# A change to a kernel

A Trainium2 kernel in raw Bass. Each change is traced through the code before it is run; then its result is given, and at the end why.

## The inputs

From the reference program:

~~~python
kernel_name = 'mk_decoder_preln_d4_seqx_r4_610c40'
~~~

The reference program's inputs, by name, type and shape:

~~~text
x: float32 [8, 256, 256]
ctx_1024: float32 [8, 256, 256]
mask_Bx1xSxS2_ik0: int32 [8, 1, 256, 256]
mask_Bx1xS2_ik0: int32 [8, 1, 256]
mask_BxS2_bk1: bool [8, 256]
L0_attn_in_proj_w: float32 [4864, 256]
L0_attn_in_proj_b: float32 [4864]
L0_attn_conv_w: float32 [2304, 4]
L0_attn_dt_bias: float32 [32]
L0_attn_A_log: float32 [32]
L0_attn_L: float32 [32, 15]
L0_attn_D: float32 [32]
L0_attn_norm_w: float32 [2048]
L0_attn_out_proj_w: float32 [256, 2048]
L0_attn_out_proj_b: float32 [256]
L0_xattn_Wq: float32 [256, 256]
L0_xattn_bq: float32 [256]
L0_xattn_Wk: float32 [256, 256]
L0_xattn_bk: float32 [256]
L0_xattn_Wv: float32 [256, 256]
L0_xattn_bv: float32 [256]
L0_xattn_Wo: float32 [256, 256]
L0_xattn_bo: float32 [256]
L0_ffn_gate_w: float32 [8, 256]
L0_ffn_gate_b: float32 [8]
L0_ffn_w1: float32 [8, 256, 256]
L0_ffn_b1: float32 [8, 256]
L0_ffn_w3: float32 [8, 256, 256]
L0_ffn_b3: float32 [8, 256]
L0_ffn_w2: float32 [8, 256, 256]
L0_ffn_b2: float32 [8, 256]
L0_ffn_ws1: float32 [512, 256]
L0_ffn_bs1: float32 [512]
L0_ffn_ws3: float32 [512, 256]
L0_ffn_bs3: float32 [512]
L0_ffn_ws2: float32 [256, 512]
L0_ffn_bs2: float32 [256]
L1_attn_Wq: float32 [256, 256]
L1_attn_Wk: float32 [256, 256]
L1_attn_Wv: float32 [256, 256]
L1_attn_Wo: float32 [256, 256]
L1_attn_bo: float32 [256]
L1_attn_w: float32 [16]
L1_attn_v: float32 [16]
L1_xattn_Wv: float32 [256, 256]
L1_xattn_Wk: float32 [256, 256]
L1_xattn_Wq: float32 [256, 256]
L1_xattn_Wo: float32 [256, 256]
L1_xattn_bo: float32 [256]
L1_ffn_w_gate: float32 [768, 256]
L1_ffn_w_up: float32 [768, 256]
L1_ffn_w_down: float32 [256, 768]
L2_attn_A: float32 [64]
L2_attn_B: float32 [64, 256]
L2_attn_C: float32 [256, 64]
L2_attn_D: float32 [256]
L2_attn_log_dt: float32 [256]
L2_ffn_switch_w: float32 [256, 8]
L2_ffn_switch_b: float32 [8]
L2_ffn_w1: float32 [8, 256, 1024]
L2_ffn_b1: float32 [8, 1024]
L2_ffn_w2: float32 [8, 1024, 256]
L2_ffn_b2: float32 [8, 256]
L3_attn_Wq: float32 [256, 256]
L3_attn_bq: float32 [256]
L3_attn_Wk: float32 [256, 256]
L3_attn_bk: float32 [256]
L3_attn_Wv: float32 [256, 256]
L3_attn_bv: float32 [256]
L3_attn_gamma: float32 [256]
L3_attn_beta: float32 [256]
L3_xattn_Wq: float32 [256, 512]
L3_xattn_Wkv: float32 [256, 1024]
L3_xattn_Wo: float32 [512, 256]
L3_xattn_ln_x_g: float32 [256]
L3_xattn_ln_x_b: float32 [256]
L3_xattn_ln_l_g: float32 [256]
L3_xattn_ln_l_b: float32 [256]
L3_xattn_ln_o_g: float32 [256]
L3_xattn_ln_o_b: float32 [256]
L3_ffn_gate_w: float32 [8, 256]
L3_ffn_we_gate: float32 [8, 256, 256]
L3_ffn_we_up: float32 [8, 256, 256]
L3_ffn_we_down: float32 [8, 256, 256]
L3_ffn_ws_gate: float32 [512, 256]
L3_ffn_ws_up: float32 [512, 256]
L3_ffn_ws_down: float32 [256, 512]
~~~

## The kernel

This version passes the check below. Parts that the changes do not touch are left out, as marked.

~~~python
from contextlib import ExitStack
import math
import numpy as np
import concourse.bass as bass
from concourse import mybir
P = 128
B, T, D = 8, 256, 256
N = B * T
NT = N // P
KD = D // P
TB = T // P
BLK = 512
NBLK = N // BLK
F32 = mybir.dt.float32
I32 = mybir.dt.int32
# ... lines 16 to 21 left out
ROWS = 8
# ... lines 23 to 39 left out
        self.filled, self.emptied, self.bufs = sig(name + "_filled"), sig(name + "_emptied"), bufs
# ... lines 41 to 52 left out
    def empty(self, ins):
        ins.then_inc(self.emptied, 1)
# ... lines 55 to 57 left out
    def link(self, ins):
        self.n += 1
        ins.then_inc(self.sem, 1)
        self.eng.wait_ge(self.sem, self.n)
class Core:
    def __init__(self, nc, ctx, dram):
        self.nc, self.dram = nc, dram
        sb = lambda name, shape, dt=F32: ctx.enter_context(nc.sbuf_tensor(name, shape, dt))
# ... lines 66 to 68 left out
        self.xT = sb("x_feat", [P, KD, N])
        self.ident = sb("ident", [P, P])
# ... lines 71 to 77 left out
        self.banks = [ctx.enter_context(nc.psum_tensor(f"bank{i}", [P, BLK], F32)) for i in range(8)]
# ... lines 79 to 81 left out
        nc, sig = self.nc, Signals(self.nc, tag)
# ... lines 83 to 98 left out
    sig = Signals(nc, tag)
# ... lines 100 to 119 left out
    sig = Signals(nc, tag)
    with ExitStack() as stack:
        sb = c.tiles(stack, tag)
        stats = sb("stats", [P, NT, 6])
        mv = sb("mv", [P, NT, 2])
        rstd = sb("rstd", [P, NT, 3])
# ... lines 126 to 194 left out
def routed(c, tag, top, F, gated, biases, renorm=False, capacity=None, shared=0, context=None):
    nc, w = c.nc, c.dram
    R, M, KINDS, SM = 8, F // P, 1 + gated, shared // P
# ... lines 198 to 202 left out
    with ExitStack() as stack:
        sb = c.tiles(stack, tag)
        xn = sb("xn", [P, top, NT, W1])
        row_ids, spare_ids = sb("row_ids", [P, top, NT]), sb("spare_ids", [P, S])
        stats, mv, rstd = sb("stats", [P, NT, 6]), sb("mv", [P, NT, 2]), sb("rstd", [P, NT, 3])
        gate, gate_b = sb("gate", [P, KD, R]), sb("gate_b", [P, R])
        iota, less64 = sb("iota", [P, S]), sb("less64", [P, R])
        tri, tri16 = sb("tri", [P, 2, P]), sb("tri16", [P, 2, P], BF16)
        ones = sb("ones", [P, R])
        prob, tmp, spot = sb("prob", [P, NT, R]), sb("tmp", [P, NT, R]), sb("spot", [P, NT, R])
        onehot = [sb(f"onehot{k}", [P, NT, R]) for k in range(top)]
        taken = sb("taken", [P, NT + 1, R], BF16)
        best, wsum = sb("best", [P, top, NT]), sb("wsum", [P, NT])
        n_tiles, upto, before = sb("n_tiles", [P, R]), sb("upto", [P, R]), sb("before", [P, R])
# ... lines 217 to 248 left out
        sig = Signals(nc, tag)
# ... lines 250 to 254 left out
        EARLY, MID, LATE = ([0, 1], [2], [3]) if shared else ([], [], [])
        FIRST = len(EARLY) * SM * KINDS
# ... lines 257 to 647 left out
                    v.tensor_copy(taken[:, 0:NT, :], onehot[0][:]).then_inc(sig("taken"), 1)
                else:
                    v.tensor_tensor(taken[:, 0:NT, :], onehot[0][:], onehot[1][:], ALU.add).then_inc(sig("taken"), 1)
# ... lines 651 to 765 left out
def softmax_attention(c, tag, H, rows, MQ, KT, DV, kind, scale, norm=None):
    nc, w = c.nc, c.dram
    NK, C = KT * P, H * DV
# ... lines 769 to 772 left out
    KC = C // P
    G = P // (rows * twins)
# ... lines 775 to 780 left out
    W = sum(nk for _, _, nk in items[0][1])
    PER_ROW = n // G
    LA, NP, NPT, NSB, RLAG = (2, 12, 8, 8, 4) if twins == 2 else (2, 6, 4, 4, 3)
    total, steps = ROWS * n, ROWS * n // G
# ... lines 785 to 799 left out
        sb = c.tiles(stack, tag)
# ... lines 801 to 810 left out
        bias = [sb(f"bias{i}", [P, TB if kind == "pairs" else 1, NK]) for i in range(2)]
# ... lines 812 to 895 left out
        sig = Signals(nc, tag)
# ... lines 897 to 1145 left out
                            vec.tensor_scalar(b_[:], m_[:], 0.0, -1e20 * scale, ALU.is_equal, ALU.mult).then_inc(sig("bias"), 1)
# ... lines 1147 to 1150 left out
                            vec.tensor_scalar(b_[:, :, 0:T], b_[:, :, 0:T], 3e38, None, ALU.mult).then_inc(sig("bias"), 1)
# ... lines 1152 to 1191 left out
                    def reciprocal(g):
                        r, i = divmod(g, n)
                        dve.wait_ge(sig("exp"), S * (g + 1))
                        rs = rsum[r % 2][:, i, :]
                        vec.reciprocal(rs, rs).then_inc(sig("reciprocal"), 1)
# ... lines 1197 to 1278 left out
        sb = c.tiles(stack, "L2x")
        xb, cb, v = ([sb(f"{n}{i}", [P, TB, D]) for i in range(k)] for n, k in (("xb", 3), ("cb", 2), ("v", 3)))
        mask = [sb(f"mask{i}", [P, T], I32) for i in range(2)]
        bias = [sb(f"bias{i}", [P, T]) for i in range(2)]
# ... lines 1283 to 1285 left out
        sig = Signals(nc, "L2x")
# ... lines 1287 to 1367 left out
                            vec.tensor_scalar(bias[r % 2][:], mask[r % 2][:], -1e9, None, ALU.mult).then_inc(sig("bias"), 1)
# ... lines 1369 to 1387 left out
        sb = c.tiles(stack, "L3xn")
# ... lines 1389 to 1392 left out
def layer1_ffn(c):
    nc, w = c.nc, c.dram
    I = 768
    MI = I // P
# ... lines 1397 to 1402 left out
        sb = c.tiles(stack, "L1f")
# ... lines 1404 to 1415 left out
        def scale_of(ch, vec, t, factor=None):
# ... lines 1417 to 1428 left out
        def clip(ch, vec, a, low=True):
# ... lines 1430 to 1432 left out
        sig = Signals(nc, "L1f")
# ... lines 1434 to 1630 left out
def layer2_attn(c):
    nc, w = c.nc, c.dram
    L, S = 64, 64
# ... lines 1634 to 1637 left out
    with ExitStack() as stack:
        sb = c.tiles(stack, "L2a")
# ... lines 1640 to 1642 left out
        with ExitStack() as inner:
# ... lines 1644 to 1646 left out
            power, ones = sw("power", [P, L]), sw("ones", [P, P])
# ... lines 1648 to 1699 left out
        sig = Signals(nc, "L2a")
        with nc.Block() as block:
# ... lines 1702 to 1732 left out
            def _(dve):
# ... lines 1734 to 1742 left out
                def join(k):
# ... lines 1744 to 1746 left out
                    for q in range(2):
                        rows = slice(4 * q, 4 * q + 4)
# ... lines 1749 to 1751 left out
                    for q in range(2):
                        rows = slice(4 * q, 4 * q + 4)
# ... lines 1754 to 1769 left out
def layer3_attn(c):
    nc, w = c.nc, c.dram
    H, DH = 16, 16
    SHIFT = 0.21
    with ExitStack() as stack:
        sb = c.tiles(stack, "L3a")
# ... lines 1776 to 1779 left out
        ones, diag = sb("ones", [P, P]), sb("blockdiag", [P, P])
# ... lines 1781 to 1790 left out
        sig = Signals(nc, "L3a")
        with nc.Block() as block:
            qk_banks, v_bank, sum_bank, turned_bank, kv_bank, out_bank = c.banks[0:2], c.banks[2], c.banks[3], c.banks[4], c.banks[5], c.banks[6]
            @block.tensor
            def _(pe):
# ... lines 1796 to 1822 left out
                def gather(r):
                    qk, rot, v = qk_r[r % 2], rot_r[r % 2], v_r[r % 2]
# ... lines 1825 to 1877 left out
            def _(dve):
                ch = Chain(dve, sig("dve_chain"))
                vec = nc.vector
                def rotate(r):
                    qk, rot, tmp = qk_r[r % 2], rot_r[r % 2], tmp_r[r % 2]
# ... lines 1883 to 1892 left out
                def normaliser(r):
                    qk, tmp, z = qk_r[r % 2], tmp_r[r % 2], z_r[r % 2]
# ... lines 1895 to 1907 left out
                def residual(r):
                    res, z, stats, mv, rstd = res_r[r % 2], z_r[r % 2], stats_r[r % 2], mv_r[r % 2], rstd_r[r % 2]
# ... lines 1910 to 1922 left out
                def finish(r):
                    res, mv, rstd = res_r[r % 2], mv_r[r % 2], rstd_r[r % 2]
# ... lines 1925 to 1946 left out
def layer0_xattn(c):
    nc, w = c.nc, c.dram
    H, DH, G = 16, 16, 4
    STEPS = H // G
    with ExitStack() as stack:
        sb = c.tiles(stack, "L0x")
# ... lines 1953 to 1956 left out
        ones, twin = sb("ones", [P, P]), sb("twin", [P, 2])
# ... lines 1958 to 1964 left out
        att = [sb(f"att{i}", [P, 3 * P]) for i in range(2 * G)]
# ... lines 1966 to 1971 left out
        sig = Signals(nc, "L0x_z")
# ... lines 1973 to 1983 left out
        sig = Signals(nc, "L0x")
        with nc.Fori(0, B // ROWS) as turn:
            with nc.Block() as block:
# ... lines 1987 to 1993 left out
                def _(pe):
# ... lines 1995 to 2009 left out
                    def prefix(r):
                        pe.wait_ge(sig("k"), r + 1)
                        bank = d_ring.claim(pe)
                        tri, k_ = causal[:, 0:P], k[r % 2]
# ... lines 2014 to 2105 left out
                def _(pool):
                    tt = nc.gpsimd.tensor_tensor
                    def keys(r):
# ... lines 2109 to 2118 left out
                def _(dve):
# ... lines 2120 to 2128 left out
                    def keys(r):
# ... lines 2130 to 2132 left out
                    def divide(r):
                        dve.wait_ge(sig("inverse"), KD * (r + 1))
                        dve.wait_ge(sig("weighted"), STEPS * (r + 1))
                        for t in range(TB):
                            ts = slice(t * P, (t + 1) * P)
# ... lines 2138 to 2148 left out
                    def add(r):
# ... lines 2150 to 2153 left out
                        dve.wait_ge(d_ring.emptied, d_ring.n_out)
# ... lines 2155 to 2183 left out
def layer0_attn(c):
    nc, w = c.nc, c.dram
    H, HD, DI, KC = 32, 64, 2048, 4
    MH = H * 16 // P
    MX = 18
    NPX, NPH = MX // 2, H // 2
# ... lines 2190 to 2211 stand in the diff
            keys.append(("O", (s - 6) // GRP, 0))
        if a % GRP == 3 and 0 <= s + 1 < PAIRS:
            keys.append(("E", s + 1, 0))
            keys += [("Z", s + 1, 0), ("Z", s + 3, 0)]
        return keys
    steps = range(FIRST, LAST)
# ... lines 2218 to 2222 left out
    with ExitStack() as stack:
        sb = c.tiles(stack, "L0a")
        wd = sb("wd", [P, 2, KD, MH * P])
        wout = sb("wout", [P, DI // P, D])
        norm = sb("norm", [P, DI // P])
        bz, bx, bd = sb("bz", [P, DI // P]), sb("bx", [P, MX]), sb("bd", [P, 2, MH])
        conv = sb("conv", [P, MX, KC])
# ... lines 2230 to 2243 stand in the diff
        xc = [sb(f"xc{i}", [P, 2, KC - 1 + T]) for i in range(3)]
        xf = [sb(f"xf{i}", [P, 2, T]) for i in range(4)]
        bc = sb("bc", [P, 2, T])
        pre, sp = sb("pre", [P, 2, MH, T]), sb("sp", [P, 2, MH, T])
        gcT = sb("gcT", [P, MH, T])
# ... lines 2249 to 2255 stand in the diff
        ex = [sb(f"ex{i}", [P, 2, T]) for i in range(3)]
        xs = [sb(f"xs{i}", [P, TB, T]) for i in range(2)]
# ... lines 2258 to 2261 left out
        ss = sb("ss", [P, TB, 4])
        stats, mv, rstd = sb("stats", [P, NT, 6]), sb("mv", [P, NT, 2]), sb("rstd", [P, NT, 3])
        normed = lambda n, j: xs[j // 2][:, j % 2, :] if n == 3 else (yzT if n == 1 else zT)[:, j, :]
        sig = Signals(nc, "L0a")
        with nc.Block() as block:
            rv = Ring(sig, "rv", c.banks[0:2])
# ... lines 2268 to 2272 left out
            def taken(eng, key):
                eng.wait_ge(emptied_by(key), n_emptied[key])
# ... lines 2275 to 2278 left out
            def _(sync):
                sync.dma_start(c.x[:, 0:4, :], c.dram["x"][:, 0:4, :]).then_inc(sig("x_first"), 16)
                for s in steps:
                    for what, rho, n in items_at(s):
                        if what == "X":
                            q = chunk(rho, n)
                            if q >= 3:
                                sync.wait_ge(sig("misc"), index[("X", *divmod(q - 3, NPX))] + 1)
                            sync.dma_start(wx[q % 3][:], w["L0a_wx"][:, :, n * 2 * P:(n + 1) * 2 * P]).then_inc(sig(f"wx{q % 3}"), 16)
# ... lines 2288 to 2294 stand in the diff
                            sync.dma_start(to, come_from).then_inc(sig("late_consts"), 16)
                    if s == FIRST + 9:
                        sync.dma_start(wout[:], w["L0a_wout"]).then_inc(sig("wout"), 16)
                    if s % GRP == 3 and 0 <= s + 1 < PAIRS:
# ... lines 2299 to 2302 left out
                        sync.dma_start(wz[b % 2][:], w["L0a_wz"][:, :, i * P:(i + GRP) * P]).then_inc(sig(f"wz{b % 2}"), 16)
                sync.wait_ge(sig("valued"), PAIRS - NPH)
# ... lines 2305 to 2307 left out
            def _(pe):
# ... lines 2309 to 2316 left out
                def turn_x(n, k):
                    bank = claim(("N", n, k))
                    if n == 0 and k == 0:
                        pe.wait_ge(sig("ident"), 16)
                    pe.wait_ge(sig("normed"), n + 1)
                    for j in range(4):
                        last = tp(bank[:, j * P:(j + 1) * P], normed(n, j)[:, k * P:(k + 1) * P], c.ident[:])
# ... lines 2324 to 2331 stand in the diff
                            last = mm(bank[:, j * T:(j + 1) * T], wx[q % 3][:, k, j * P:(j + 1) * P], x(k), start=(k == 0), stop=(k == KD - 1))
                    last.then_inc(sig("misc"), 1)
# ... lines 2334 to 2339 stand in the diff
                        for k in range(KD):
                            last = mm(bank[:, j * T:(j + 1) * T], wd[:, i, k, (m + j) * P:(m + j + 1) * P], x(k), start=(k == 0), stop=(k == KD - 1))
# ... lines 2342 to 2349 left out
                def inner(rho, _):
# ... lines 2351 to 2354 left out
                def turn_rows(what, rho, t):
                    bank = claim((what, rho, t))
                    pe.wait_ge(sig("direct" if what == "TU" else "offset"), rho + 1)
# ... lines 2358 to 2369 left out
                def output(q, _):
                    bank = claim(("O", q, 0))
                    pe.wait_ge(sig("yz"), GRP * (q + 1))
                    if q == 0:
                        pe.wait_ge(sig("wout_scaled"), 1)
# ... lines 2375 to 2380 left out
                def squares(r, _):
                    bank = claim(("SS", r, 0))
                    pe.wait_ge(sig("summed"), (NPH // 2 - 1) * (r + 1))
# ... lines 2384 to 2387 left out
                def picks(g):
                    r, i = divmod(g, NPH)
                    if i == 0:
                        pe.wait_ge(sig("R"), r + 1)
                    two = [None, None]
                    for j in range(2):
                        for d in range(2):
                            if j == 0:
                                two[d] = rv.claim(pe)
                            h = 2 * (i + d) + j
                            rows = slice(h % 8 // 2 * 32, h % 8 // 2 * 32 + 32)
                            last = mm(two[d][:, j * T:(j + 1) * T], pick[rows, j, :], R[r % 2][rows, h // 8, :], start=True, stop=True)
# ... lines 2400 to 2406 stand in the diff
                    bank, (r, i) = claim(("E", g, 0)), divmod(g, NPH)
                    pe.wait_ge(sig("far_scales"), 2 * (r + 1))
                    for d in range(GRP):
# ... lines 2410 to 2417 left out
                def values(g):
# ... lines 2419 to 2424 left out
                    pe.wait_ge(sig("att"), g + 1)
# ... lines 2426 to 2428 left out
                    for t in range(TB):
                        ts = slice(t * P, (t + 1) * P)
# ... lines 2431 to 2436 left out
                for s in steps:
# ... lines 2438 to 2441 left out
                    if s == -2:
                        pe.wait_ge(sig("late_consts"), 16 * len(late_consts))
# ... lines 2444 to 2451 left out
            def _(act):
                a = nc.scalar.activation
                def empty(ins, key):
                    ins.then_inc(emptied_by(key), 1)
# ... lines 2456 to 2473 left out
                def far_scales(rho):
                    act.wait_ge(sig("nb"), rho + 1)
                    a(R8[rho % 2][:], R8[rho % 2][:], ACT.Exp).then_inc(sig("far_scales"), 1)
                    a(source_w[rho % 2][:], nb[rho % 2][:, 0, :], ACT.Exp).then_inc(sig("far_scales"), 1)
                def decays(rho, n):
                    key = ("D", rho, n)
                    bank = turned_out(act, key)
                    if n == 0 and rho:
                        act.wait_ge(sig("R"), rho)
# ... lines 2483 to 2487 left out
                    for j in range(2):
                        last = a(pre[:, i, m + j, :], bank[:, j * T:(j + 1) * T], ACT.Identity, bias=bd[:, i, m + j:m + j + 1],
                                 scale=lcol[:, m + j:m + j + 1] if i == 0 else 1.0)
                    empty(last, key)
                def take_x_turned(n, k):
                    key = ("N", n, k)
                    bank = turned_out(act, key)
# ... lines 2495 to 2501 stand in the diff
                    if q >= 3:
# ... lines 2503 to 2506 left out
                def first_tap(rho, p):
# ... lines 2508 to 2515 left out
                    for j in range(2):
                        a(xf[q % 4][:, j, :], xc[q % 3][:, j, 0:T], ACT.Copy, scale=conv[:, 2 * p + j, 0:1]).then_inc(sig("tap"), 1)
                def silu(rho, p):
# ... lines 2519 to 2522 left out
                    a((bc if p == 0 else xf[q % 4])[:], xf[q % 4][:], ACT.Silu).then_inc(sig("silu"), 1)
                def take_x(rho, p):
                    key = ("XT", rho, p)
                    bank = turned_out(act, key)
                    if p == 1 and rho >= 2:
                        act.wait_ge(sig("valued"), NPH * (rho - 1))
                    empty(a(xt[rho % 2][:, :, (p - 1) * T:p * T], bank[:].rearrange("p (t e) -> p t e", t=TB), ACT.Copy), key)
# ... lines 2530 to 2538 left out
                def square(g):
                    r, k = g // NPH, g % NPH // 2
                    act.wait_ge(sig("yz"), g + 2)
                    if k == 0 and r:
                        turned_out(act, ("SS", r - 1, 0))
                    n = (NPH // 2 - 1) * r + k
                    if k and n >= 3:
# ... lines 2546 to 2551 stand in the diff
                spreads(1, slice(0, 4))
                act.wait_ge(sig("first_consts"), 16 * len(first_consts))
                act.wait_ge(sig("pads"), 3)
                for s in steps:
                    rho, at = s // NPH + 1, s % NPH
# ... lines 2557 to 2571 stand in the diff
                                decays(rho, n)
# ... lines 2573 to 2615 stand in the diff
                def add_squares(g):
                    r, k = g // NPH, g % NPH // 2
                    pool.wait_ge(sig("squared"), g // 2 + 1)
                    if k:
                        n = (NPH // 2 - 1) * r + k
# ... lines 2621 to 2632 stand in the diff
            def _(dve):
# ... lines 2634 to 2636 left out
                def empty(ins, key):
                    ins.then_inc(emptied_by(key), 1)
                by_head = lambda a: a.rearrange("p t (h d) -> p t h d", d=HD)
                def variance(ts):
# ... lines 2641 to 2643 left out
                    for t in ts:
                        last = vec.bn_aggr(mv[:, t, :], stats[:, t, :])
# ... lines 2646 to 2655 stand in the diff
                        last = vec.tensor_scalar(normed(n, j), c.x[:, t, :], mv[:, t, 0:1], rstd[:, t, 2:3], ALU.subtract, ALU.mult)
                    last.then_inc(sig("normed"), 1)
                def values(n):
# ... lines 2659 to 2666 left out
                    vec.tensor_tensor(by_head(xs[n % 2][:]), by_head(xt[r % 2][:, :, (p - 1) * T:p * T]),
                       coef[r % 2][:, :, hs].unsqueeze(3).to_broadcast([P, TB, 4, HD]), ALU.mult).then_inc(sig("xs"), 1)
                    if p == 1:
                        dve.wait_ge(sig("far_scales"), 2 * (r + 1))
                    vec.tensor_tensor(xw[n % 2][:].rearrange("p (h d) -> p h d", d=HD), by_head(xt[r % 2][:, :, (p - 1) * T:p * T])[:, 0],
                       source_w[r % 2][:, hs].unsqueeze(2).to_broadcast([P, 4, HD]), ALU.mult).then_inc(sig("xw"), 1)
# ... lines 2673 to 2675 left out
                    empty(vec.tensor_tensor(far[g // 2 % 2][:], bank, rise[g // GRP % 2][:, g % GRP:g % GRP + 2, :], ALU.mult), ("F", g, 0))
# ... lines 2677 to 2687 left out
                def masked_rows(g):
# ... lines 2689 to 2704 stand in the diff
                    dve.wait_ge(sig("valued"), g + 1)
                    taken(dve, ("Z", g - g % 2, 0))
# ... lines 2707 to 2709 left out
                    taken(dve, ("F", g - g % 2, 0))
                    ch.link(vec.tensor_tensor(y_bank[:, P:T], y_bank[:, P:T], far[g // 2 % 2][:, g % 2, :], ALU.add))
# ... lines 2712 to 2752 stand in the diff
                    for t in range(TB):
                        key = ("TU", rho, t)
                        bank = turned_out(dve, key)
                        empty(vec.tensor_scalar(coef[rho % 2][:, t, :], heads(bank), qdiag[:, t:t + 1], None, ALU.mult), key)
                    taken(dve, ("TU", rho, TB - 1))
# ... lines 2758 to 2766 stand in the diff
                def biases(rho):
                    for t in range(TB):
                        key = ("TN", rho, t)
# ... lines 2770 to 2772 left out
                    vec.sem_inc(sig("nb"), 1)
# ... lines 2774 to 2778 left out
                def mean_square(r):
                    key = ("SS", r, 0)
                    bank = turned_out(dve, key)
                    empty(vec.tensor_scalar(ss[:, :, 1], bank[:, 0:TB], 1.0 / DI, 1e-5, ALU.mult, ALU.add), key)
                    taken(dve, key)
# ... lines 2784 to 2790 stand in the diff
                    xr = c.x[:, r * TB:(r + 1) * TB, :]
# ... lines 2792 to 2801 stand in the diff
                vec.tensor_tensor(bd[:, 1, :], bd[:, 1, :], dtb[:], ALU.add).then_inc(sig("bd"), 1)
                for s in steps:
                    rho, at = s // NPH + 1, s % NPH
# ... lines 2805 to 2808 left out
                    if 0 <= s < PAIRS:
                        attend(s)
                    if s % 2 == 0 and 0 <= s < PAIRS:
# ... lines 2812 to 2855 stand in the diff
def pack(inputs):
    i = {k: np.asarray(v) for k, v in inputs.items()}
    a = {}
    def rows(w):
# ... lines 2860 to 2974 left out
        sig = Signals(nc, "last")
# ... lines 2976 to 2993 left out
~~~

## The check

Each version is built for the chip and then run in the instruction-level simulator with its race detector on. The run must end, and the outputs must be finite and agree with the reference within bounds. A version can fail by a data race, a semaphore race, a deadlock, NaN or inf, wrong values, a read of memory that it has not written, or a refusal by the build. The simulator fills memory that was never written with NaN and refuses most reads of bytes that still belong to an earlier tile.

## Change 1, to the kernel above

~~~diff
--- before.py
+++ after.py
@@ -2190,22 +2190,22 @@
     PAIRS = B * NPH
     GRP = 4
     NZ, NY = 7, 6
-    A_AT = {0: [("X", 0), ("X", 1)], 1: [("D", 0)], 2: [("D", 1), ("D", 2)], 3: [("D", 3), ("X", 2)], 4: [("XT", 1), ("QK", 0)],
-            6: [("TU", 0), ("TU", 1)], 7: [("X", 3)], 8: [("X", 4), ("XT", 2), ("TN", 0), ("TN", 1)], 9: [("X", 5)], 10: [("X", 6)],
-            12: [("X", 7), ("XT", 3), ("XT", 4), ("XT", 5)], 13: [("X", 8)]}
-    CONV_AT = {0: 0, 1: 1, 3: 2, 7: 3, 8: 4, 9: 5, 10: 6, 12: 7, 13: 8}
-    SILU_AT = {3: (0, 1), 7: (2,), 11: (3, 4, 5), 15: (6, 7, 8)}
+    A_AT = {0: [("D", 0), ("D", 1)], 1: [("D", 2), ("D", 3)], 4: [("X", 0), ("X", 1)], 5: [("X", 2)], 8: [("X", 3), ("X", 4)],
+            9: [("X", 5), ("QK", 0), ("XT", 1), ("XT", 2)], 10: [("TU", 0), ("TU", 1)], 12: [("X", 6), ("X", 7), ("TN", 0), ("TN", 1)],
+            13: [("X", 8), ("XT", 3), ("XT", 4), ("XT", 5)]}
+    CONV_AT = {4: 0, 5: 1, 6: 2, 8: 3, 9: 4, 10: 5, 12: 6, 13: 7, 14: 8}
+    SILU_AT = {7: (0, 1, 2), 11: (3, 4, 5), 15: (6, 7, 8)}
     BLOCK_AT = {13: (1, 2), 14: (3,)}
     FIRST, LAST = -NPH, PAIRS + 6
     def items_at(s):
         rho, a = s // NPH + 1, s % NPH
-        keys = [("XT", rho - 1, p) for p in (6, 7, 8)] if a == 0 and 1 <= rho <= B else []
+        keys = [("F", s - 1, 0)] if s % 2 == 1 and 0 <= s - 1 < PAIRS else []
         if rho < B:
             keys += [("N", 0, 0), ("N", 0, 1)] if s == FIRST else []
             keys += [(what, rho, n) for what, n in A_AT.get(a, [])]
             keys += [("N", n, k) for n in BLOCK_AT.get(a, []) for k in range(KD)] if rho == 0 else []
-        if s % 2 == 1 and 0 <= s - 1 and s - 1 < PAIRS:
-            keys.append(("F", s - 1, 0))
+        if a == 1 and 1 <= rho <= B:
+            keys += [("XT", rho - 1, p) for p in (6, 7, 8)]
         if a == 3 and rho >= 2:
             keys.append(("SS", rho - 2, 0))
         if a % GRP == 2 and 0 <= s - 6 and s - 6 < PAIRS:
@@ -2230,14 +2230,14 @@
         lcol, nega, dtb = sb("lcol", [P, MH]), sb("nega", [P, MH]), sb("dtb", [P, MH])
         dh, bo = sb("dh", [P, H]), sb("bo", [P, D])
         pick, pick8 = sb("pick", [P, 2, P]), sb("pick8", [P, GRP, P])
-        um, vm, tri = sb("um", [P, T]), sb("vm", [P, P]), sb("tri", [P, P])
-        ones = sb("ones", [P, P])
+        um, vm, near = sb("um", [P, T]), sb("vm", [P, P]), sb("near", [P, 3, P])
+        ones, tiny = near[:, 1, :], sb("tiny", [P, 1])
         row = lambda n: w[n].rearrange("(a n) -> a n", a=1)
         first_consts = [(bx[:], w["L0a_bx"]), (conv[:], w["L0a_conv"]), (bd[:], w["L0a_bd"]), (lcol[:], w["L0a_l"]), (dtb[:], w["L0a_dtb"]),
                         (nega[:], w["L0a_alog"])]
         late_consts = [(norm[:], w["L0a_norm"]), (bz[:], w["L0a_bz"]), (dh[:], row("L0a_d").to_broadcast([P, H])),
                        (bo[:], row("L0a_bo").to_broadcast([P, D])), (pick[:], w["L0a_pick"]), (pick8[:], w["L0a_pick8"]), (um[:], w["L0a_u"]),
-                       (vm[:], w["L0a_v"]), (tri[:], w["tri_strict_ones"][:, 0, :]), (ones[:], w["tri_strict_ones"][:, 1, :])]
+                       (vm[:], w["L0a_v"]), (near[:, 0:2, :], w["tri_strict_ones"][:, 0:2, :]), (near[:, 2, :], w["tri_strict_ones"][:, 0, :])]
         wx = [sb(f"wx{i}", [P, KD, 2 * P]) for i in range(3)]
         wz = [sb(f"wz{i}", [P, KD, GRP * P]) for i in range(2)]
         zT, yzT = sb("zT", [P, NZ, T]), sb("yzT", [P, NY, T])
@@ -2249,7 +2249,7 @@
         R, R8 = ([sb(f"{n}{i}", [P, MH, k]) for i in range(2)] for n, k in (("R", T), ("R8", P)))
         nb, coef = ([sb(f"{n}{i}", [P, TB, H]) for i in range(2)] for n in ("nb", "coef"))
         qk = [sb(f"qk{i}", [P, 3 * P]) for i in range(2)]
-        gend = sb("gend", [P, MH, TB])
+        gend = sb("gend", [P, MH])
         rise = [sb(f"rise{i}", [P, GRP, P]) for i in range(2)]
         qdiag, dtmp = sb("qdiag", [P, TB]), sb("dtmp", [P, TB, P])
         ru = [sb(f"ru{i}", [P, 2, T]) for i in range(2)]
@@ -2288,7 +2288,7 @@
                     if s == FIRST:
                         for i, name in enumerate(("L0a_wdl", "L0a_wdt")):
                             sync.dma_start(wd[:, i], w[name]).then_inc(sig(f"wd{i}"), 16)
-                    if s == FIRST + 3:
+                    if s == FIRST + 5:
                         for n in range(1, NBLK):
                             sync.dma_start(c.x[:, 4 * n:4 * n + 4, :], c.dram["x"][:, 4 * n:4 * n + 4, :]).then_inc(sig("x_others"), 16)
                         for to, come_from in late_consts:
@@ -2324,8 +2324,6 @@
                     last.then_inc(sig("misc"), 1)
                 def project(rho, p):
                     bank, x, q = claim(("X", rho, p)), rows_of(rho), chunk(rho, p)
-                    if p == 0 and rho % 2 == 0:
-                        taken(pe, ("N", rho // 2, KD - 1))
                     pe.wait_ge(sig(f"wx{q % 3}"), 16 * (q // 3 + 1))
                     for j in range(2):
                         for k in range(KD):
@@ -2334,6 +2332,8 @@
                 def decays(rho, n):
                     bank, x = claim(("D", rho, n)), rows_of(rho)
                     i, m = n // 2, n % 2 * 2
+                    if n == 0 and rho % 2 == 0:
+                        taken(pe, ("N", rho // 2, KD - 1))
                     if rho == 0 and m == 0:
                         pe.wait_ge(sig(f"wd{i}"), 16)
                     for j in range(2):
@@ -2400,7 +2400,7 @@
                             if j == 1:
                                 rv.fill(last)
                 def exponents(g):
-                    pe.wait_ge(sig("ru"), g + 1)
+                    pe.wait_ge(rv.emptied, g + 1)
                     bank = rs.claim(pe)
                     rs.fill(mm(bank[:], vm[:], ru[g % 2][:].rearrange("p j t -> p (j t)"), start=True, stop=True))
                 def rises(g, _):
@@ -2495,7 +2495,9 @@
                     empty(a(c.xT[:, k, n * BLK:(n + 1) * BLK], bank[:], ACT.Copy), key)
                 def spreads(n, rows):
                     act.wait_ge(sig("var_eps"), n)
-                    a(rstd[:, rows, 1], rstd[:, rows, 0], ACT.Sqrt).then_inc(sig("std"), 1)
+                    a(rstd[:, rows, 1], rstd[:, rows, 0], ACT.Ln).then_inc(sig("log_var"), 1)
+                    act.wait_ge(sig("log_var"), n)
+                    a(rstd[:, rows, 2], rstd[:, rows, 1], ACT.Exp, scale=-0.5).then_inc(sig("rstd"), 1)
                 def biased(rho, p):
                     key, q = ("X", rho, p), chunk(rho, p)
                     bank = turned_out(act, key)
@@ -2546,6 +2548,7 @@
                         act.wait_ge(sig("summed"), n - 2)
                     pair = yzT[:, g % NY:g % NY + 2, :].rearrange("p k t -> p (k t)")
                     a(sq[n % 2][:] if k else sum_sq[:], pair, ACT.Square).then_inc(sig("squared"), 1)
+                nc.scalar.preload_act_table_set("natural_log_exp_and_others")
                 act.dma_start(c.ident[:], c.dram["ident"]).then_inc(sig("ident"), 16)
                 for to, come_from in first_consts:
                     act.dma_start(to, come_from).then_inc(sig("first_consts"), 16)
@@ -2557,15 +2560,17 @@
                     if s == FIRST:
                         for k in range(KD):
                             take_x_turned(0, k)
-                    if s == FIRST + 7:
+                    if s == FIRST + 8:
                         spreads(2, slice(4, NT))
                     if s == -1:
                         act.wait_ge(sig("late_consts"), 16 * len(late_consts))
                     if 0 <= s < PAIRS:
                         exps(s)
-                    if at == 0 and 1 <= rho <= B:
-                        for p in (6, 7, 8):
-                            take_x(rho - 1, p)
+                    if at == 4 and rho >= 2:
+                        act.wait_ge(sig("mean_sq"), rho - 1)
+                        a(ss[:, :, 2], ss[:, :, 1], ACT.Ln).then_inc(sig("log_mean_sq"), 1)
+                        act.wait_ge(sig("log_mean_sq"), rho - 1)
+                        a(ss[:, :, 3], ss[:, :, 2], ACT.Exp, scale=-0.5).then_inc(sig("rms"), 1)
                     if rho < B:
                         for what, n in A_AT.get(at, []):
                             if what == "D":
@@ -2573,43 +2578,44 @@
                             if what == "X":
                                 biased(rho, n)
                                 first_tap(rho, n)
-                            if what == "XT" and at == 4:
-                                pass
-                            elif what == "XT":
+                            if what == "XT":
                                 take_x(rho, n)
                         if rho == 0:
                             for n in BLOCK_AT.get(at, []):
                                 for k in range(KD):
                                     take_x_turned(n, k)
-                        if at == 4 and rho == 0:
+                        if at == 13:
+                            far_scales(rho)
+                    if at == 1 and 1 <= rho <= B:
+                        for p in (6, 7, 8):
+                            take_x(rho - 1, p)
+                    if s % 2 == 0 and 0 <= s - 4 < PAIRS:
+                        square(s - 4)
+                    if rho < B:
+                        if at == 2 and rho == 0:
                             a(nega[:], nega[:], ACT.Exp).then_inc(sig("a"), 1)
-                        if at == 4:
+                        if at == 2:
                             for i in range(2):
                                 act.wait_ge(sig("magnitude"), 2 * rho + i + 1)
                                 a(sp[:, i], sp[:, i], ACT.Exp, scale=-1.0).then_inc(sig("exp"), 1)
                             for i in range(2):
                                 act.wait_ge(sig("exp"), 2 * rho + i + 1)
                                 a(sp[:, i], sp[:, i], ACT.Ln, bias=1.0).then_inc(sig("log1p"), 1)
-                            take_x(rho, 1)
-                        if at == 9:
-                            far_scales(rho)
-                        if at == 6:
-                            act.wait_ge(sig("floored"), rho + 1)
-                            a(sp[:, 0], sp[:, 0], ACT.Ln).then_inc(sig("logs"), 1)
-                            a(sp[:, 1], sp[:, 1], ACT.Ln).then_inc(sig("logs"), 1)
-                    if s % 2 == 0 and 0 <= s - 4 < PAIRS:
-                        square(s - 4)
-                    if at in SILU_AT:
+                        if at == 5:
+                            act.wait_ge(sig("direct"), rho + 1)
+                            act.wait_ge(sig("steps"), rho + 1)
+                            for i in range(2):
+                                a(sp[:, i], sp[:, i], ACT.Ln, bias=tiny[:, 0:1]).then_inc(sig("logs"), 1)
+                    if at % GRP == 3:
+                        nc.scalar.preload_act_table(ACT.Silu)
                         if rho < B:
-                            for p in SILU_AT[at]:
+                            for p in SILU_AT.get(at, ()):
                                 silu(rho, p)
                         if 0 <= s + 1 < PAIRS:
                             take_rises(s + 1)
                             gates(s + 1)
                             gates(s + 3)
-                    if at == 4 and rho >= 2:
-                        act.wait_ge(sig("mean_sq"), rho - 1)
-                        a(ss[:, :, 2], ss[:, :, 1], ACT.Sqrt).then_inc(sig("rms"), 1)
+                        nc.scalar.preload_act_table_set("natural_log_exp_and_others")
             @block.gpsimd
             def _(pool):
                 tt = nc.gpsimd.tensor_tensor
@@ -2621,12 +2627,20 @@
                         if k > 1:
                             pool.wait_ge(sig("summed"), n - 1)
                         tt(sum_sq[:], sum_sq[:], sq[n % 2][:], ALU.add).then_inc(sig("summed"), 1)
-                pool.wait_ge(sig("late_consts"), 16 * len(late_consts))
-                pool.wait_ge(sig("wout"), 16)
-                for k in range(DI // P):
-                    last = nc.gpsimd.tensor_scalar(wout[:, k, :], wout[:, k, :], norm[:, k:k + 1], None, ALU.mult)
-                last.then_inc(sig("wout_scaled"), 1)
+                def scale_steps(rho):
+                    pool.wait_ge(sig("softplus"), rho + 1)
+                    for m in range(MH):
+                        last = nc.gpsimd.tensor_scalar(R[rho % 2][:, m, :], sp[:, 1, m, :], nega[:, m:m + 1], None, ALU.mult)
+                    last.then_inc(sig("steps"), 1)
                 for s in steps:
+                    if s % NPH == 3 and s // NPH + 1 < B:
+                        scale_steps(s // NPH + 1)
+                    if s == FIRST + 10:
+                        pool.wait_ge(sig("late_consts"), 16 * len(late_consts))
+                        pool.wait_ge(sig("wout"), 16)
+                        for k in range(DI // P):
+                            last = nc.gpsimd.tensor_scalar(wout[:, k, :], wout[:, k, :], norm[:, k:k + 1], None, ALU.mult)
+                        last.then_inc(sig("wout_scaled"), 1)
                     if s % 2 == 0 and 0 <= s - 4 < PAIRS:
                         add_squares(s - 4)
             @block.vector
@@ -2646,10 +2660,6 @@
                     ch.link(last)
                     rows = slice(ts[0], ts[-1] + 1)
                     vec.tensor_scalar(rstd[:, rows, 0], mv[:, rows, 1], 1e-5, None, ALU.add).then_inc(sig("var_eps"), 1)
-                def inverse(n, ts):
-                    dve.wait_ge(sig("std"), n)
-                    rows = slice(ts[0], ts[-1] + 1)
-                    ch.link(vec.reciprocal(rstd[:, rows, 2], rstd[:, rows, 1]))
                 def normalised(n):
                     for j in range(4):
                         t = 4 * n + j
@@ -2689,16 +2699,13 @@
                     bank = rv.take(dve)
                     if g >= 2:
                         dve.wait_ge(rs.filled, g - 1)
-                    ins = vec.tensor_tensor(ru[g % 2][:], bank[:].rearrange("p (j t) -> p j t", j=2),
-                                            um[:].unsqueeze(1).to_broadcast([P, 2, T]), ALU.mult)
-                    ins.then_inc(sig("ru"), 1)
-                    dve.wait_ge(sig("ru"), g + 1)
-                    vec.sem_inc(rv.emptied, 1)
+                    rv.empty(vec.tensor_tensor(ru[g % 2][:], bank[:].rearrange("p (j t) -> p j t", j=2),
+                                               um[:].unsqueeze(1).to_broadcast([P, 2, T]), ALU.mult))
                 def attend(g):
                     dve.wait_ge(rs.emptied, g + 1)
-                    near = qk[g // NPH % 2][:].rearrange("p (k t) -> p k t", k=3)[:, 0:3:2, :]
+                    inner = qk[g // NPH % 2][:].rearrange("p (k t) -> p k t", k=3)[:, 0:3:2, :]
                     weights = ex[g % 3][:].rearrange("p j (b t) -> p j b t", b=TB)
-                    vec.tensor_tensor(weights, weights, near.unsqueeze(1).to_broadcast([P, 2, TB, P]), ALU.mult).then_inc(sig("att"), 1)
+                    vec.tensor_tensor(weights, weights, inner.unsqueeze(1).to_broadcast([P, 2, TB, P]), ALU.mult).then_inc(sig("att"), 1)
                 def gated(g):
                     if g == 0:
                         turned_out(dve, ("N", 1, KD - 1))
@@ -2712,41 +2719,33 @@
                     vec.tensor_tensor(yzT[:, g % NY, :], y_bank[:, 0:T], zT[:, g % NZ, :], ALU.mult).then_inc(sig("yz"), 1)
                 def magnitude(rho, i):
                     taken(dve, ("D", rho, 2 * i + 1))
-                    vec.scalar_tensor_tensor(out=f(sp[:, i]), in0=f(pre[:, i]), scalar=-1.0, in1=f(pre[:, i]),
-                                             op0=ALU.mult, op1=ALU.max).then_inc(sig("magnitude"), 1)
+                    vec.tensor_scalar(f(sp[:, i]).bitcast(I32), f(pre[:, i]).bitcast(I32), 0x7FFFFFFF, None, ALU.bitwise_and).then_inc(sig("magnitude"), 1)
                 def softplus(rho):
                     for i in range(2):
                         dve.wait_ge(sig("log1p"), 2 * rho + i + 1)
                         last = vec.scalar_tensor_tensor(out=f(sp[:, i]), in0=f(pre[:, i]), scalar=0.0, in1=f(sp[:, i]),
                                                         op0=ALU.max, op1=ALU.add)
-                    ch.link(last)
+                    last.then_inc(sig("softplus"), 1)
+                    dve.wait_ge(sig("softplus"), rho + 1)
+                    vec.tensor_tensor(f(pre[:, 1]), f(sp[:, 0]), f(sp[:, 1]), ALU.mult).then_inc(sig("direct"), 1)
                 def scan(rho):
                     g = R[rho % 2]
-                    vec.tensor_tensor(f(pre[:, 1]), f(sp[:, 0]), f(sp[:, 1]), ALU.mult).then_inc(sig("direct"), 1)
-                    for m in range(MH):
-                        last = vec.tensor_scalar(g[:, m, :], sp[:, 1, m, :], nega[:, m:m + 1], None, ALU.mult)
-                    ch.link(last)
-                    dve.wait_ge(sig("direct"), rho + 1)
-                    vec.tensor_scalar(f(sp[:, 0]), f(sp[:, 0]), 1e-9, None, ALU.max)
-                    vec.tensor_scalar(f(sp[:, 1]), f(sp[:, 1]), 1e-37, None, ALU.max).then_inc(sig("floored"), 1)
+                    dve.wait_ge(sig("steps"), rho + 1)
                     for m in range(MH):
                         for t in range(TB):
-                            ts = slice(t * P, (t + 1) * P)
-                            last = vec.tensor_tensor_scan(gcT[:, m, ts], ones[:], g[:, m, ts], 0.0, ALU.mult, ALU.add)
+                            first, end = t * P, (t + 1) * P - 1
+                            back = lambda a: a[:, m, first:end][:, ::-1]
+                            after = lambda a: a[:, m, first + 1:end + 1][:, ::-1]
+                            last = vec.tensor_tensor_scan(back(gcT), ones[:, 0:P - 1], after(g), 0.0, ALU.mult, ALU.subtract)
                     ch.link(last)
-                    by_block = gcT[:].rearrange("p m (b t) -> p m b t", b=TB)
-                    ch.link(vec.tensor_copy(gend[:], by_block[:, :, :, P - 1]))
-                    ch.link(vec.tensor_tensor(by_block, by_block, gend[:].unsqueeze(3).to_broadcast([P, MH, TB, P]), ALU.subtract))
+                    ch.link(vec.tensor_tensor(gend[:], g[:, :, P], gcT[:, :, P], ALU.subtract))
                 heads = lambda bank: bank[:].rearrange("p (h j) -> p h j", j=16)[:, :, 0]
                 def products(rho):
                     key = ("QK", rho, 0)
                     bank = turned_out(dve, key)
-                    vec.tensor_tensor(dtmp[:, 0, :], bank[:, 0:P], c.ident[:], ALU.mult)
-                    ch.link(vec.tensor_tensor(dtmp[:, 1, :], bank[:, T:T + P], c.ident[:], ALU.mult))
-                    of_row = qk[rho % 2]
-                    vec.tensor_tensor(of_row[:, 0:P], bank[:, 0:P], tri[:], ALU.mult)
-                    vec.tensor_copy(of_row[:, P:T], bank[:, P:T])
-                    empty(vec.tensor_tensor(of_row[:, T:3 * P], bank[:, T:3 * P], tri[:], ALU.mult), key)
+                    blocks = bank[:, 0:3 * P].rearrange("p (k t) -> p k t", k=3)
+                    ch.link(vec.tensor_tensor(dtmp[:], blocks[:, 0:3:2, :], c.ident[:].unsqueeze(1).to_broadcast([P, TB, P]), ALU.mult))
+                    empty(vec.tensor_tensor(qk[rho % 2][:].rearrange("p (k t) -> p k t", k=3), blocks, near[:], ALU.mult), key)
                     taken(dve, key)
                     ch.link(vec.tensor_reduce(qdiag[:], dtmp[:], AX.X, ALU.add))
                 def direct(rho):
@@ -2758,9 +2757,9 @@
                     vec.tensor_tensor(coef[rho % 2][:], coef[rho % 2][:], dh[:].unsqueeze(1).to_broadcast([P, TB, H]), ALU.add).then_inc(sig("coef"), 1)
                 def levels(rho):
                     dve.wait_ge(sig("logs"), 2 * rho + 1)
-                    ch.link(vec.tensor_tensor(f(sp[:, 0]), f(sp[:, 0]), f(pre[:, 0]), ALU.min))
+                    ch.link(vec.scalar_tensor_tensor(out=f(sp[:, 0]), in0=f(sp[:, 0]), scalar=math.log(1e-9), in1=f(pre[:, 0]), op0=ALU.max, op1=ALU.min))
                     ch.link(vec.tensor_tensor(f(R[rho % 2][:]), f(sp[:, 0]), f(gcT[:]), ALU.add))
-                    vec.tensor_tensor(R8[rho % 2][:], R[rho % 2][:, :, P:T], gend[:, :, 1:TB].to_broadcast([P, MH, P]), ALU.add).then_inc(sig("R"), 1)
+                    vec.tensor_tensor(R8[rho % 2][:], R[rho % 2][:, :, P:T], gend[:].unsqueeze(2).to_broadcast([P, MH, P]), ALU.add).then_inc(sig("R"), 1)
                 def offset(rho):
                     dve.wait_ge(sig("logs"), 2 * rho + 2)
                     vec.tensor_tensor(f(sp[:, 1]), f(sp[:, 1]), f(gcT[:]), ALU.subtract).then_inc(sig("offset"), 1)
@@ -2784,7 +2783,6 @@
                     vec.sem_inc(sig("mean_sq"), 1)
                 def finish(r):
                     dve.wait_ge(sig("rms"), r + 1)
-                    ch.link(vec.reciprocal(ss[:, :, 3], ss[:, :, 2]))
                     for t in range(TB):
                         last = vec.scalar_tensor_tensor(out=yacc[:, t, :], in0=yacc[:, t, :], scalar=ss[:, t, 3:4], in1=bo[:], op0=ALU.mult, op1=ALU.add)
                     ch.link(last)
@@ -2792,10 +2790,12 @@
                     vec.tensor_tensor(xr, xr, yacc[:], ALU.add)
                 for i in range(3):
                     vec.memset(xc[i][:, :, 0:KC - 1], 0.0).then_inc(sig("pads"), 1)
+                vec.memset(gcT[:].rearrange("p m (b t) -> p m b t", b=TB)[:, :, :, P - 1], 0.0)
+                vec.memset(tiny[:], 1e-37).then_inc(sig("tiny"), 1)
                 dve.wait_ge(sig("pads"), 3)
                 dve.wait_ge(sig("x_first"), 16)
                 variance(range(4))
-                inverse(1, range(4))
+                dve.wait_ge(sig("rstd"), 1)
                 normalised(0)
                 dve.wait_ge(sig("first_consts"), 16 * len(first_consts))
                 vec.tensor_tensor(bd[:, 0, :], bd[:, 0, :], lcol[:], ALU.mult).then_inc(sig("bd"), 1)
@@ -2812,44 +2812,43 @@
                         values(s // 2)
                     if s % 2 == 1 and 0 <= s - 1 < PAIRS:
                         across(s - 1)
+                    if at == 3 and rho >= 2:
+                        mean_square(rho - 2)
                     if rho < B:
-                        if at == 2:
+                        if at == 1:
                             magnitude(rho, 0)
-                        if at == 3:
                             magnitude(rho, 1)
                         if at == 3 and rho == 0:
+                            dve.wait_ge(sig("a"), 1)
+                            ch.link(vec.tensor_scalar(nega[:], nega[:], -1.0, None, ALU.mult))
+                        if at == 3:
+                            softplus(rho)
+                        if at == 6 and rho == 0:
                             dve.wait_ge(sig("x_others"), 16 * (NBLK - 1))
                             variance(range(4, NT))
-                        if at == 4 and rho == 0:
                             dve.wait_ge(sig("late_consts"), 16 * len(late_consts))
-                        if at == 4:
-                            softplus(rho)
+                        if at == 7:
+                            scan(rho)
+                        if at == 9:
                             products(rho)
-                        if at == 5 and rho == 0:
-                            dve.wait_ge(sig("a"), 1)
-                            ch.link(vec.tensor_scalar(nega[:], nega[:], -1.0, None, ALU.mult))
-                        if at == 5:
-                            scan(rho)
-                        if at == 6:
+                        if at == 10:
                             direct(rho)
+                        if at == 11:
+                            offset(rho)
                             levels(rho)
-                        if at == 7:
-                            offset(rho)
-                        if at == 8:
+                        if at == 12:
                             biases(rho)
                         if at in CONV_AT:
                             convolve(rho, CONV_AT[at])
                         if at == 11 and rho == 0:
-                            inverse(2, range(4, NT))
+                            dve.wait_ge(sig("rstd"), 2)
                             for n in range(1, NBLK):
                                 if n == 2:
                                     turned_out(dve, ("N", 0, KD - 1))
                                 normalised(n)
                     if at % GRP == 2 and 0 <= s - 6 < PAIRS:
                         output((s - 6) // GRP)
-                    if at == 3 and rho >= 2:
-                        mean_square(rho - 2)
-                    if at == 5 and rho >= 2:
+                    if at == 4 and rho >= 2:
                         finish(rho - 2)
         sig.clear()
         sig.close()
~~~

### Trace

1. The diff, in order.
- Tables: `A_AT`, `CONV_AT`, `SILU_AT`, `items_at`. D moves to steps 0-1, X to 4-13, F to the front, XT 6-8 to step 1.
- Buffers: `tri`/`ones` become `near` [P,3,P]; `tiny` is new; `gend` shrinks to [P,MH].
- Late DMA moves to FIRST+5. The N wait moves from `project` to `decays`.
- `ru` semaphore is replaced by `rv.emptied`.
- `spreads` and the rms step become Ln then Exp(-0.5); table preloads are added.
- GpSimd gets `scale_steps` (R from sp) and a later `wout` scaling.
- Vector: `inverse` goes; `magnitude` by bit mask; reversed scan; fused `products`; reordered `offset`/`levels`.

2. Do consumers still empty banks in key order? `n_emptied[key]` relies on that. ScalarE at step 9 has X5, XT1, XT2; at 13 X8, XT3-5, then N blocks; at 1 D2, D3, then XT 6-8; at 3 E, Z, Z. All match. VectorE at 3 takes F by `across`, then SS; `mean_square` was moved forward but still follows. At 9 it takes F then QK; at 10 TU0, TU1, then O; at 12 TN. All match `items_at`.

3. `near`: the DMAs fill planes 0-1 with tri and ones and plane 2 with tri. The list still has ten entries, matching `16 * len(late_consts)`. The first VectorE reader is scan at step 7, after the step-6 wait for rho 0. Sync issues at FIRST+5, where of the X loads only X0, X1 and X2 (q=0 to 2) are ahead, and they have no `misc` wait. The local name `near` in `attend` became `inner`, so no shadowing remains. In `products` the planes give tri, 1, tri on blocks 0, 1, 2, as before, and only one tensor input is in PSUM.

4. Does removing the N wait from `project` expose xT? D0 precedes X0 for each rho on PE, and `taken(pe, ("N", rho // 2, KD - 1))` now stands in D0 for even rho. An odd rho uses the same block. Closed.

5. Does `rv.emptied >= g+1` mean ru is written? `picks` claims two banks for two heads, and `masked_rows(g)` takes one and empties it once. The increment rides the `tensor_tensor` writing ru, so value g+1 means ru g landed. The reuse wait `rs.filled, g - 1` remains.

6. `spreads`: Ln increments `log_var`, ScalarE waits n, and Exp writes plane 2 and increments `rstd`. VectorE waits 1 and 2 before `normalised(0)` and `normalised(1..3)`. `var_eps` 2 comes at VectorE step 6, the ScalarE wait at step 8. rms is likewise: `mean_sq` at step 3, two activations at 4, `finish` at 4. ScalarE does rms before X0 and X1, so convolve(0), which precedes `finish`, adds no cycle.

7. sp/pre/R. Magnitudes at step 1 follow D1 and D3. Exp and Ln run at 2, softplus at 3. The product into pre[:,1] waits `softplus`, and GpSimd waits the same count before reading sp[:,1]. nega is negated and linked before softplus, so GpSimd sees it. The in-place Ln at 5 waits both `direct` and `steps`, so neither reader of sp is overtaken. Scan waits `steps`.

8. Can GpSimd overwrite R[rho%2] while PE still picks from row rho-2? `softplus(rho)` follows VectorE's consumption of picks for row rho-1, and the Trainium skill on the tensor engine states that matmuls complete in program order. Earlier picks are therefore finished. Likewise `R >= rho`, waited by `decays`, follows `direct(rho-1)`, hence PE's TU reads of pre[:,1].

9. Scan arithmetic. Output runs from end-1 down to first, input from end down to first+1, with state = state*1 - g. So gcT[t] is minus the sum of g after t, which is the old cumulative value minus gend. Column P-1 of each block is zeroed once and never rewritten. gend = g[P] - gcT[P] is the total of block 1, the old `gend[:, :, 1:TB]`. Lengths are 127 each.

10. Floors. Ln(x + 1e-37) replaces Ln(max(x,1e-37)) on sp[:,1] and Ln(max(x,1e-9)) on sp[:,0], where max with log(1e-9) now precedes the min. Both stay finite. `tiny` is [P,1]; its memset precedes the VectorE work signalling `direct`, and the Trainium skill describes VectorE's queue as strict FIFO. Intermediate linked waits also stand between. `tiny` itself has no printed waiter, which harms nothing.

11. The mask 0x7FFFFFFF on an int32 view clears the sign. In raw-bit mode, the Trainium skill's page on scalar operands says, an immediate is a raw 32-bit pattern, so the value survives. The `::-1` steps are plain negative element steps.

12. Table sets: Exp and Ln share `natural_log_exp_and_others`; Silu is used only between the two preloads at steps 3, 7, 11 and 15, where `gates` also sits.

13. xc slot q%3: X6 needs convolve(3) at step 8, X8 needs convolve(5) at 10. xf slot q%4: X5 (step 9) shares with p=1, whose XT1 follows in the same step; PE needs bank releases for that, and silus that ScalarE ran at step 7. X7 (step 12) shares with p=3, whose XT3 is at step 13. Could ScalarE in step 12 wait for PE step 13 while PE needs ScalarE? XT3's claim needs a bank used some keys back among TN0, TN1, F, X8. TN1 is released by VectorE in step 12, harmless. F at step 13 is released after `attend(13)`, which needs `exps(13)`, behind X7. With only two misc banks that would be a cycle; with three it is not. The ring size and `first_tap`'s wait are in lines left out, so no fault can be established.

14. GpSimd `wout` scaling at FIRST+10 follows its DMA at FIRST+9; PE waits `wout_scaled` only at output 0. Row 0 steps come earlier at FIRST+3, which avoids blocking.

15. Weighing: no printed line shows a race, bad value or unwritten read. The riskiest new access is GpSimd writing R and reading sp, closed by `pool.wait_ge(sig("softplus"), rho + 1)` and the `steps` wait before Ln. The residual doubt is a hang around X7 and XT3. The forecast is a pass.

Verdict before the run: it passes the check (chance of passing: 64 in 100).

### Result

The version passed the check. It also gave the right result on a Trainium2 chip.

## Why change 1 passed

A near version read memory that it had not written, or went out of bounds:

~~~text
RuntimeError: Attempt to read data for sbuf tensor x_feat (id: 9) accessed memory that's uninitialized
~~~

From that version to this one:

~~~diff
--- before.py
+++ after.py
@@ -2200,5 +2200,5 @@
     def items_at(s):
         rho, a = s // NPH + 1, s % NPH
-        keys = []
+        keys = [("F", s - 1, 0)] if s % 2 == 1 and 0 <= s - 1 < PAIRS else []
         if rho < B:
             keys += [("N", 0, 0), ("N", 0, 1)] if s == FIRST else []
@@ -2207,6 +2207,4 @@
         if a == 1 and 1 <= rho <= B:
             keys += [("XT", rho - 1, p) for p in (6, 7, 8)]
-        if s % 2 == 1 and 0 <= s - 1 and s - 1 < PAIRS:
-            keys.append(("F", s - 1, 0))
         if a == 3 and rho >= 2:
             keys.append(("SS", rho - 2, 0))
@@ -2327,6 +2325,4 @@
                 def project(rho, p):
                     bank, x, q = claim(("X", rho, p)), rows_of(rho), chunk(rho, p)
-                    if p == 0 and rho % 2 == 0:
-                        taken(pe, ("N", rho // 2, KD - 1))
                     pe.wait_ge(sig(f"wx{q % 3}"), 16 * (q // 3 + 1))
                     for j in range(2):
@@ -2337,4 +2333,6 @@
                     bank, x = claim(("D", rho, n)), rows_of(rho)
                     i, m = n // 2, n % 2 * 2
+                    if n == 0 and rho % 2 == 0:
+                        taken(pe, ("N", rho // 2, KD - 1))
                     if rho == 0 and m == 0:
                         pe.wait_ge(sig(f"wd{i}"), 16)
~~~

The easiest place to break was the first read of `c.xT` on TensorE. `A_AT` now puts `("D", 0), ("D", 1)` at step 0 and `("X", 0)` only at step 4, so `decays`, not `project`, reads a row's features first. In the kernel before the change X came first, so the wait in `project` covered the decays behind it on the same queue.

This version keeps it right with `if n == 0 and rho % 2 == 0:` and `taken(pe, ("N", rho // 2, KD - 1))` in `decays`. That wait needs ScalarE to have emptied the turned block, which is `take_x_turned` copying it into `c.xT`. One block is 512 columns, two rows of 256, so even rows suffice.

The near version kept the wait in `project`. Its message names `x_feat`, the name given to `self.xT`, and says uninitialized: likely row 0's first decay matmul, since the message names no instruction and `rows_of` is left out. The rule comes from the code and the message: the wait must stand before the first reader in issue order. The `F` key also moved between the two versions, but the message does not point to it.

The trace in hindsight. The forecast was right. Step 4 decided it: it put D0 before X0 and found the moved wait. Two steps are inexact.

Step 5, "claims two banks for two heads": `h = 2 * (i + d) + j` gives four heads, two per bank.

Step 8, "consumption of picks for row rho-1": at step 3 VectorE has attended only pairs 0 to 3 of that row's 16, which still puts all of row rho-2 behind it.

Step 13 left its question open, because the bank count and `first_tap`'s wait are in lines left out; the run shows no hang there. The pass also agrees with step 10 that the lack of a printed waiter for `tiny` harms nothing.

To carry over. When a schedule table is reordered so that a different stage reads a buffer first, check that the wait for the buffer's writer now stands in that stage, ahead of its first read.
